# A change to a kernel

A Trainium2 kernel in raw Bass. Each change is traced through the code before it is run; then its result is given, and at the end why.

## The inputs

From the reference program:

~~~python
kernel_name = 'mk_conv_preact_d2_conv_nchw192_r2_4ca40f'
~~~

The reference program's inputs, by name, type and shape:

~~~text
x: float32 [4, 96, 128, 128]
L0_conv_ln_w: float32 [96]
L0_conv_ln_b: float32 [96]
L0_conv_q_w: float32 [96, 96]
L0_conv_q_dw: float32 [96, 1, 3, 3]
L0_conv_kv_w: float32 [48, 96]
L0_conv_kv_dw: float32 [48, 1, 3, 3]
L0_conv_proj_w: float32 [96, 96]
L0_conv_temperature: float32 [8, 1, 1]
L1_conv_w1: float32 [96, 96, 1, 1]
L1_conv_w3: float32 [96, 96, 3, 3]
L1_conv_w5: float32 [96, 96, 5, 5]
L1_conv_wd: float32 [96, 96, 3, 3]
L1_conv_wf: float32 [96, 384, 1, 1]
~~~

## The kernel

This version passes the check below. Parts that the changes do not touch are left out, as marked.

~~~python
from contextlib import ExitStack
import concourse.bass as bass
from concourse import mybir
def build_program(nc, x, ln_w, ln_b, q_w, q_dw, kv_w, kv_dw, proj_w, temperature, w1, w3, w5, wd, wf, out):
    f32, f16, bf16, i32 = mybir.dt.float32, mybir.dt.float16, mybir.dt.bfloat16, mybir.dt.int32
    ALU = mybir.AluOpType
    ACT = mybir.ActivationFunctionType
    AX = mybir.AxisListType
    B, C, H, W = x.shape
    P = 128
    HEADS, GROUPS = 8, 32
    CG = C // GROUPS
    KV = kv_w.shape[0]
    KC = KV // 2
    HD = C // HEADS
    CO = C + KV
    QK = C + KC
    EPS = 1e-5
    BANK = 512
    AR = BANK // W
    AT = H // AR
# ... lines 22 to 30 left out
    LR = 8
    LS = H // LR
    XL = LR * W // BANK
# ... lines 34 to 51 left out
    PARTS = ((0, 2 * RW, PART), (PART, PART + 3 * RW, BLK))
# ... lines 53 to 67 left out
    with ctx:
        def sb(name, shape, dt=f32):
            return ctx.enter_context(nc.sbuf_tensor(name, shape, dt))
        START = 12
# ... lines 72 to 75 left out
        def plain_sem(name):
            return ctx.enter_context(nc.semaphore(name))
        X = sb("X", [C, H * W])
        WORK = CO * H
        region = sb("region", [P, 26478])
# ... lines 81 to 103 left out
        small = sb("small", [P, 48])
        nsums = sb("nsums", [C, 2 * AT])
        epsc = sb("epsc", [P, 2])
        amask = sb("amask", [C, KC])
        tsums = sb("tsums", [C, 3 * (AT // 4) + 2])
        ps = ctx.enter_context(nc.psum_tensor("ps", [P, 8, BANK], f32))
        pq = region[:, 0:2 * AR * CO].rearrange("p (i r c) -> p i r c", i=2, r=AR)
        y1 = work[0:C, 0:AD * BANK].rearrange("p (i n) -> p i n", i=AD)
        sq = [t.rearrange("p (r c) -> p r c", r=AR) for t in (region[:, 1152:1152 + AR * C], work[:, 2048:2048 + AR * C])]
        vr, sd, rr = (work[:, a:a + AD * AR].rearrange("p (i r) -> p i r", i=AD) for a in (2432, 2448, 2464))
        stage = [work[0:C, j * BANK:(j + 1) * BANK] for j in range(3)]
        stats = work[0:C, 6180:6180 + AT * 6].rearrange("p (t s) -> p t s", s=6)
        junk = region[0:C, 0:2 * BANK].bitcast(bf16)
# ... lines 117 to 121 left out
        VPAIRS = H // VR
        EARLY = 2
        KEPT = VPAIRS - EARLY
        vs = [t.rearrange("p (r c) -> p r c", r=VR) for t in
              [region[:, GROUPS_QK * SLOT + k * VR * VP:GROUPS_QK * SLOT + (k + 1) * VR * VP] for k in range(3)] +
              [work[:, AT * P + k * VR * VP:AT * P + (k + 1) * VR * VP] for k in range(3)]]
        S = [work[:, a:a + VR * QK // 2].bitcast(f16).rearrange("p (r c) -> p r c", r=VR) for a in (0, 1024, 1984, 2944)]
        strip_at = lambda k: S[0] if k == 0 else S[1 + (k - 1) % 3]
        assert len(vs) == KEPT and GROUPS_QK * SLOT + 3 * VR * VP <= Q_AT + QK * H
        VBANK = (1, 2, 1, 2, 4, 5, 6, 7)
        Qf = region[:, Q_AT:WORK_AT]
        RING = SLOTS * BLK
        ring = lambda k: region[:, k * RING // 2:(k + 1) * RING // 2].bitcast(f16).rearrange("p (s e) -> p s e", e=BLK)
# ... lines 135 to 141 left out
        assert OB_AT + UR * W == 26478
        f32at = lambda a, n: region[0:C, a:a + n]
        ob = f32at(OB_AT, UR * W)
# ... lines 145 to 147 left out
        assert LOWF_AT + 5 * BLK // 2 <= PLNF_AT and 5 * NPT * PC <= 5 * BLK // 2 and (YF + 5) * RW <= 5 * BLK // 2
        def buffers(u):
            nb = 5 if u == 0 else unit_blocks(u)
            low_at, pln_at, y2_at, cs_at = (LOWF_AT, PLNF_AT, Y2F_AT, CSF_AT) if u == 0 else (LOW_AT, PLN_AT, Y2_AT, CSUM_AT)
            low = region[0:C, low_at:low_at + nb * BLK // 2].bitcast(f16).rearrange("p (k e) -> p k e", e=BLK)
# ... lines 153 to 168 left out
        rawdw = Qf[:, 7392:7392 + 9 * CO].rearrange("p (m d) -> p m d", d=3)
        turned = Qf[:, 5000:5000 + 3 * CO]
# ... lines 171 to 173 left out
        wT = Qf[0:C, 9000:9000 + CO]
        wTs = Qf[0:C, 9150:9150 + CO]
        lnbb = Qf[0:C, 9300:9300 + P]
        res = Qf[:, 9500:9500 + 3 * 43].rearrange("p (k i) -> p k i", k=3)
        onesr = Qf[0:1, 9700:9700 + P]
        dwrow = Qf[0:1, 13000:13000 + 9 * CO]
        center = Qf[0:C, 9900:9900 + C]
        ones = Qf[0:C, 10000:10000 + P]
        sqfold = Qf[0:C, 10400:10400 + 5 * 5 * C].rearrange("p (y n) -> p y n", y=5)
        tapsum = Qf[:, 10200:10200 + QK]
# ... lines 184 to 190 stand in the diff
        MEANX, VARX, SAX, SBIX, MG2 = 23, 24, 27, 28, 29
        OSCS = ((OSC, 1.0), (OSC_MHALF, -0.5), (OSC_MSIXTH, -1.0 / 6), (OSC_SIXTH, 1.0 / 6), (OSC_THIRD, 1.0 / 3),
                (OSC_THIRDS, 2.0 / 3), (OSC_HALF, 0.5))
        def pair(name):
            return [sem(name + "0"), sem(name + "1")]
        s_w = plain_sem("weights_loaded")
        s_first = [plain_sem("first_rows_loaded%d" % k) for k in range(LS)]
# ... lines 198 to 200 left out
        s_pool0 = plain_sem("constants_made")
        s_pt = plain_sem("setup_products")
        s_dv = plain_sem("setup_vector_steps")
        s_fold = plain_sem("setup_scalar_steps")
        s_fmax = plain_sem("folded_weights_squared")
        s_V = plain_sem("depthwise_taps_turned")
        s_spread = plain_sem("depthwise_taps_spread")
        s_taps = plain_sem("depthwise_taps_copied")
        s_split = plain_sem("weight_split_steps")
# ... lines 210 to 219 left out
        s_pq = sem("scaled_tile")
# ... lines 221 to 227 left out
        s_vs = sem("value_strips")
        s_g = sem("gram_products")
        s_gb = sem("gram_second_part_copied")
        s_vt = sem("value_strips_turned")
        s_vc = sem("value_strips_copied")
# ... lines 233 to 238 stand in the diff
        s_nsh = sem("next_shift")
        s_y2 = sem("normed_rows")
        s_fp = sem("first_unit_rows_by_pool")
        s_pl0 = sem("first_unit_rows_by_vector")
        s_fix = sem("first_unit_mean_returned")
# ... lines 244 to 257 left out
        s_acc = sem("output_steps")
        s_res = sem("residual_added")
        s_pre = sem("last_unit_residual_added")
        s_out = sem("output_written")
        NPL, NH, NL, NCV, NACC = 8, 8, 4, 5, 11
        NFP, NPL0 = 13, 9
# ... lines 264 to 276 stand in the diff
        N_MEAN2 = N_MBLK + 3
        N_VG2, N_AFF2 = N_MEAN2 + 7, N_MEAN2 + 9
        NST, NPST = N_AFF2, 7
        block = ctx.enter_context(nc.Block())
        class Steps:
            def __init__(self, s, base=0):
                self.s, self.base, self.n = s, base, 0
            def done(self, ins):
                ins.then_inc(self.s, 1)
                self.n += 1
            def value(self):
                return self.base + self.n
        def place_groups(queue, signal, dst, low, at, m, k, part):
            x, z, end = PARTS[part]
            last = z - x
            queue.dma_start(dst[64:96, :, x:z - 2], low[64:96, :, x + 2:z]).then_inc(signal, 16)
            queue.dma_start(lo[64:96, at:at + m, z:end], low[64:96, k:k + m, z:end]).then_inc(signal, 16)
            queue.dma_start(lo[96:P, at:at + m, z:end - 1], low[64:96, k:k + m, z + 1:end]).then_inc(signal, 16)
        def place_first(queue, b, part, tiles=True, groups=True):
            low = buffers(0)[1]
            x, end = PARTS[part][0], PARTS[part][2]
            signal = s_firstp[part]
            queue.wait_ge(s_l, b * UNITS * NL + 2 * part + 2 + START)
            if tiles:
                queue.dma_start(hi[C:P, 0:5, x:end], low[0:32, :, x:end]).then_inc(signal, 16)
                queue.dma_start(hi2[C:P, 0:5, x:end], low[32:64, :, x:end]).then_inc(signal, 16)
                queue.dma_start(lo[0:32, 0:5, x:end], low[64:96, :, x:end]).then_inc(s_firstlo[part], 16)
                queue.dma_start(lo[32:64, 0:5, x:end - 1], low[64:96, :, x + 1:end]).then_inc(s_firstlo[part], 16)
            if groups:
                place_groups(queue, s_firstlo[part], lo[:, 0:5], low, 0, BPU, 1, part)
        def copy_block(queue, i):
            at, to = 5 * i + BPU, 5 * (1 - i)
            for t, rows, x, end in ((hi, slice(0, P), 0, BLK), (hi2, slice(0, P), 0, BLK),
                                    (lo, slice(0, 64), 0, PART - 1), (lo, slice(0, 64), PART, BLK - 1),
                                    (lo, slice(64, 96), 0, 2 * RW - 2), (lo, slice(64, 96), PART, PART + 3 * RW - 2)):
                queue.dma_start(t[rows, to, x:end], t[rows, at, x:end]).then_inc(s_dup[i], 16)
        @block.sync
        def _(sync):
            loads = [
# ... lines 316 to 320 left out
                (dwrow[:, 9 * C:9 * CO], kv_dw.rearrange("(o c) u a b -> o (c u a b)", o=1)),
# ... lines 322 to 329 left out
            assert len(loads) == NLOADS
            for m in range(LS):
                sync.dma_start(X[:, m * LR * W:(m + 1) * LR * W],
                               x[0:1, :, m * LR:(m + 1) * LR, :].rearrange("o c h w -> (o c) (h w)")).then_inc(s_first[m], 16)
# ... lines 334 to 339 left out
            def place_weights():
# ... lines 341 to 352 left out
                assert len(places) == NPLACES
# ... lines 354 to 365 left out
            def write_out(b, u):
# ... lines 367 to 372 left out
                sync.dma_start(out[b:b + 1, :, rows, :].rearrange("o c h w -> (o c) (h w)"), ob[:, 0:r * W]).then_inc(s_out, 16)
# ... lines 374 to 399 left out
        def _(pool):
            n = [0]
            def link(ins):
                n[0] += 1
                ins.then_inc(s_pool0, 1)
                pool.wait_ge(s_pool0, n[0])
# ... lines 406 to 436 left out
            pool.wait_ge(s_dv, N_RES)
# ... lines 438 to 448 left out
            pool.wait_ge(s_dv, N_QKS)
            turning.done(pool.tensor_scalar(V[:, :, 0:3 * QK], V[:, :, 0:3 * QK], col(QKS, P), None, ALU.mult))
            assert turning.n == N_TURNED
            def split_weights():
# ... lines 453 to 456 left out
                pool.wait_ge(s_fold, N_COPIES + 6 + 5)
# ... lines 458 to 498 left out
            for b in range(B):
                def biased(t, i):
                    pool.wait_ge(s_pq, b * AT + t + 1 + START)
                    pool.tensor_tensor(Q[:, :, bass.ds(t * AR, AR)].rearrange("p c r -> p r c"), pq[:, i],
                                       cbias[:].unsqueeze(1).broadcast_to([P, AR, CO]), ALU.add).then_inc(s_q, 1)
# ... lines 504 to 511 left out
                def first_planes():
                    _, _, pln, yb, cs = buffers(0)
                    rows = X[:, 0:(4 * OR + OR) * W].rearrange("p (r j c) -> p r c j", j=HC, c=2)
                    taps = lambda t, c, count: rows[:, t + 1:t + 1 + 4 * OR, c] \
                        .rearrange("p (k t) j -> p k t j", t=OR)[:, :, 0:count]
                    slots = lambda x, end, c: pln[:, 1:5, x * RW:end * RW] \
                        .rearrange("p k (t c j) -> p k t c j", c=2, j=PC)[:, :, :, c, 1:1 + HC]
                    plane = lambda k, end, x: pln[:, k:end, x * RW:(x + 1) * RW]
                    twice = f32at(Y2F_AT + YF * RW, 4 * RW).rearrange("p (k e) -> p k e", k=4)
                    def done(n):
                        pool.wait_ge(s_fp, b * NFP + n + START)
                    def take(dst, a, d):
                        pool.tensor_tensor(dst, a, d, ALU.subtract).then_inc(s_fp, 1)
# ... lines 525 to 530 left out
                    done(3)
                    take(twice, plane(1, 5, 4), plane(1, 5, 3))
                    done(5)
                    take(plane(1, 5, 3), twice, plane(1, 5, 3))
                    for n in (8, 10):
                        for c in range(2):
                            take(slots(4, 5, c)[:, :, 0], slots(4, 5, c)[:, :, 0], taps(1, c, 1)[:, :, 0])
                        done(n)
# ... lines 539 to 542 left out
                def residual(u, r):
                    pool.wait_ge(s_acc, (b * UNITS + u + 1) * NACC + START)
                    pool.tensor_tensor(ob[:, 0:r * W], ob[:, 0:r * W], X[:, bass.ds(u * UR * W, r * W)], ALU.add).then_inc(s_res, 1)
                def differences(u, whole, half):
# ... lines 547 to 553 left out
                    pool.tensor_tensor(pln[:, :, (3 + half) * RW:(4 + half) * RW], at(2 + half), at(1 + half), ALU.subtract) \
# ... lines 555 to 571 left out
        def _(pe):
            setup = Steps(s_pt)
            mm, tr = nc.tensor.matmul, nc.tensor.transpose
            idc = ident[0:C, 0:C]
            pe.wait_ge(s_w, NLOADS * 16)
            pe.wait_ge(s_pool0, NPOOL)
            for k in range(3):
                mm(ps[:, 5 + k, 0:3 * CO], onesr, dwrow[:, 3 * CO * k:3 * CO * (k + 1)], start=True, stop=True).then_inc(s_spread, 1)
            setup.done(tr(ps[0:C, 0, 0:C], qw, idc))
            setup.done(tr(ps[0:C, 0, C:CO], kvw, ident[0:KV, 0:KV]))
# ... lines 582 to 591 stand in the diff
                    pe.wait_ge(s_taps, 3)
                if t == 20:
                    pe.wait_ge(s_fold, 1)
                dy, dx = divmod(t, 5)
                terms = [(k5[:, :, t], 2)]
                if 1 <= dy <= 3 and 1 <= dx <= 3:
                    terms.append((k3[:, :, (dy - 1) * 3 + dx - 1], 1))
                if dy % 2 == 0 and dx % 2 == 0:
                    terms.append((kd[:, :, dy // 2 * 3 + dx // 2], 3))
                if t == TAPS // 2:
                    terms.append((raw1, 0))
                for m, (w, br) in enumerate(terms):
                    last = mm(ps[0:C, (4 + t // 5) % 8, t % 5 * C:(t % 5 + 1) * C], w, wfT[:, br, :],
# ... lines 605 to 613 stand in the diff
            def group_mean(st, moment, ready, bank):
# ... lines 615 to 624 stand in the diff
                st = Steps(s_pst, N_PPRE + b * NPST)
                sv = N_PRE + b * NST
                with pe.Fori(0, AT // AD) as t4:
                    for i in range(AD):
                        n = b * AT + t4 * AD + i
                        pe.wait_ge(s_acc, (b * UNITS - 1) * NACC + (5, 9, 8, 0)[i] + START)
                        pe.wait_ge(s_y1, n + 1 + START)
                        pe.wait_ge(s_pq, n + 1 - AD + START)
                        for r in range(AR):
                            last = mm(ps[:, 2 * i + r // 2, r % 2 * 256:r % 2 * 256 + NP], y1[:, i, r * W:(r + 1) * W],
                                      proj[:], start=True, stop=True)
                        last.then_inc(s_pa, 1)
                pe.wait_ge(s_pq, b * AT + AT - AD + 1 + START)
                keep_warm(0, 16)
                def depthwise(k2, lows):
                    for i in range(2):
# ... lines 641 to 646 left out
                        for c in range(DC):
# ... lines 648 to 650 left out
                            o = ps[:, 4 + 2 * i + c // 3, c % 3 * H:(c % 3 + 1) * H]
                            src = Q[:, bass.ds((k2 * 2 + i) * DC + c, 1), :].rearrange("p o h -> p (o h)")
                            mm(o, T[:, i, 3 * c + 1, 0:W], src, start=True, stop=False)
                            mm(o[:, 1:H], T[:, i, 3 * c, 0:W], src[:, 0:H - 1], start=False, stop=False)
                            last = mm(o[:, 0:H - 1], T[:, i, 3 * c + 2, 0:W], src[:, 1:H], start=False, stop=True)
# ... lines 656 to 661 left out
                def turned_values(first, count):
                    for k in range(first, first + count):
# ... lines 664 to 671 left out
                def gram(k):
                    pe.wait_ge(s_S, b * VPAIRS + k + 1 + START)
                    for r in range(VR):
                        last = mm(ps[0:QK, 0, 0:2 * QK].rearrange("p (g e) -> p g e", g=GROUPS_QK),
# ... lines 676 to 679 left out
                group_mean(st, MEANX, sv + N_MEANN, 3)
                pe.wait_ge(s_qkl, (b + 1) * 2 * GROUPS_QK + START)
                for k in range(VPAIRS):
                    gram(k)
                    if k == VPAIRS // 2 - 1:
                        group_mean(st, VG, sv + N_VGN, 3)
# ... lines 686 to 689 left out
                st.done(mm(ps[0:C, 3, 0:KC], att[C:QK, 2 * P:2 * P + C], ident[C:QK, C:QK], start=True, stop=True))
                turned_values(EARLY + 1, 2)
                pe.wait_ge(s_st, sv + N_RNK + START)
                st.done(mm(ps[0:C, 0, 0:KC], att[C:QK, P:P + C], att[C:QK, P + C:P + QK], start=True, stop=True))
                turned_values(EARLY + 3, 2)
                pe.wait_ge(s_st, sv + N_ATT + START)
                st.done(mm(ps[:, 3, 0:C], att[0:C, 3 * P:4 * P], pT[:], start=True, stop=True))
# ... lines 697 to 699 left out
                for k in range(SETS):
                    if k == 1:
                        pe.wait_ge(s_vc, (b + 1) * VPAIRS + START)
                    for j in range(AR):
                        if k >= 2 and j % 2 == 0:
                            pe.wait_ge(s_x1, (b * SETS + k - 2) * 2 + j // 2 + 1 + START)
                        mm(ps[0:C, 4 * (k % 2) + j, :], mblk[VP * j:VP * (j + 1), :],
                           vT[VP * j:VP * (j + 1), k * BANK:(k + 1) * BANK], start=True, stop=True).then_inc(s_o, 1)
# ... lines 708 to 711 left out
                group_mean(st, VG, sv + N_VG2, 7)
                keep_warm(0, 22)
                def unit(u, i, k2, first, blocks, last_unit=False):
                    n = b * UNITS + u
                    at = 5 * i
                    for g, p in enumerate(POINTS):
                        bank = BANKS[2 if last_unit else i][g]
                        if g == 0:
                            if first:
# ... lines 721 to 738 left out
                        if first and g == 2:
                            pe.wait_ge(s_h, n * NH + 8 + START)
                            pe.wait_ge(s_firstp[1], (b + 1) * FIRSTP + START)
                        split, late = g == 0 or first and g == 2, []
                        for c, ck in enumerate((1, 2, 0)):
# ... lines 744 to 760 left out
                            if split and ck == 0:
                                if first:
# ... lines 763 to 765 left out
                                for at_, w, src in late:
                                    mm(at_, w, src, start=False, stop=True, skip_group_check=True)
                            for k, (w, src) in enumerate(steps):
# ... lines 769 to 771 left out
                                last = mm(o, w, src, start=k == 0, stop=k == len(steps) - 1, skip_group_check=split and ck > 0)
# ... lines 773 to 780 left out
                assert st.n == NPST
        @block.scalar
        def _(act):
            act.wait_ge(s_pool0, NPOOL)
            for k in range(3):
                act.wait_ge(s_spread, k + 1)
                act.activation(rawdw.rearrange("p m d -> p (m d)")[:, 3 * CO * k:3 * CO * (k + 1)], ps[:, 5 + k, 0:3 * CO],
                               ACT.Copy).then_inc(s_taps, 1)
            act.wait_ge(s_pt, 7)
# ... lines 790 to 810 stand in the diff
                act.wait_ge(s_l, b * UNITS * NL + START)
                act.wait_ge(s_xfirst, b * 2 * 16 + START)
                def normed(t, i):
                    act.wait_ge(s_pa, b * AT + t + 1 - AD + START)
                    act.activation(y1[:, i, :], X[:, bass.ds(t * BANK, BANK)], ACT.Identity,
                                   bias=col(SBIX), scale=col(SAX)).then_inc(s_y1, 1)
                def squares(t, i):
                    act.wait_ge(s_pa, b * AT + t + 1 + START)
                    act.wait_ge(s_vr, b * AT + t - 1 + START)
                    act.activation(sq[i % 2], ps[:, 2 * i:2 * i + 2, :].rearrange("p b (r c) -> p (b r) c", r=2)[:, :, CO:NP],
                                   ACT.Square, scale=float(C) ** -0.5).then_inc(s_sq, 1)
                def deviations(t, i):
                    act.wait_ge(s_vr, b * AT + t + 1 + START)
                    act.activation(sd[:, i, :], vr[:, i, :], ACT.Sqrt, bias=epsc[:, 0:1]).then_inc(s_sd, 1)
# ... lines 825 to 830 stand in the diff
                        squares(t4 * AD + i, i)
                        normed(t4 * AD + AD + i, i)
                        deviations(t4 * AD + i, i)
                with act.Fori(0, AT // AD - 2) as t4:
                    quad(t4)
                act.wait_ge(s_xlast, b * 16 + START)
# ... lines 837 to 840 left out
                if b < 1:
                    act.wait_ge(s_dv, N_WSC)
                    for k in range(5):
                        act.activation(folded[:, k], folded[:, k], ACT.Copy, scale=col(WSC)).then_inc(s_fold, 1)
                def evict(k2, i, values=False):
                    act.wait_ge(s_dw, b * DK + k2 * 2 + i + 1 + START)
                    if values:
                        act.activation(Q[:, bass.ds((k2 * 2 + i) * DC, DC), :].rearrange("p (k c) h -> p k (c h)", k=2),
                                       ps[:, 4 + 2 * i:6 + 2 * i, 0:3 * H], ACT.Copy).then_inc(s_qd, 1)
                        return
                    act.activation(HL[:, bass.ds(k2, 1), :, DC * i:DC * (i + 1)].rearrange("p o h (k c) -> p (o h) k c", k=2),
                                   ps[:, 4 + 2 * i:6 + 2 * i, 0:3 * H].rearrange("p k (c h) -> p h k c", c=3),
                                   ACT.Copy).then_inc(s_qd, 1)
                def next_sums(c, j, loads, first=False):
# ... lines 855 to 857 left out
                    total = act.activation(ps[0:C, 2 if j == 1 else 3, :], stage[j], ACT.Copy,
                                           accum_out=nsums[:, bass.ds(c, 1)])
                    if first:
                        total.then_inc(s_nsh, 1)
                        act.wait_ge(s_nsh, b * 2 + 1 + START)
                        act.activation(col(NSH), nsums[:, 0:1], ACT.Copy, scale=-1.0 / BANK).then_inc(s_nsh, 1)
                        act.wait_ge(s_nsh, b * 2 + 2 + START)
                    act.wait_ge(s_ns, b * AT + c + START)
                    act.activation(stage[j], stage[j], ACT.Square, bias=col(NSH),
                                   accum_out=nsums[:, bass.ds(AT + c, 1)]).then_inc(s_ns, 1)
                def pair_of(k2, count, first=False, values=False):
                    evict(k2, 0, values)
                    for j in range(count):
                        if j == 1:
                            evict(k2, 1, values)
                        next_sums(k2 * 3 + j, j, b * (11 if j < 2 else 10) + k2 + 1, first and j == 0)
# ... lines 874 to 882 left out
                def values(k):
                    if k >= KEPT:
                        act.wait_ge(s_vt, b * VPAIRS + k - KEPT + 1 + START)
                    act.activation(vs[k % KEPT][:, :, 0:KC].rearrange("p (r j) c -> p j r c", j=4),
                                   Q[:, QK:CO, k * VR:(k + 1) * VR].rearrange("p c (j r) -> p j r c", j=4),
                                   ACT.Copy).then_inc(s_vs, 1)
                def values_out(first, count):
                    for k in range(first, first + count):
                        act.wait_ge(s_vt, b * VPAIRS + k + 1 + START)
                        act.activation(vT[:, k * BANK:(k + 1) * BANK], ps[:, VBANK[k], :], ACT.Copy).then_inc(s_vc, 1)
                for k in range(KEPT):
                    values(k)
                deviation(N_PPRE + b * NPST + 2, 3)
# ... lines 896 to 900 left out
                act.activation(att[0:QK, 2 * P:2 * P + QK].rearrange("p (g e) -> p g e", e=GC),
                               ps[0:QK, 0, 0:2 * QK].rearrange("p (g e) -> p g e", e=2 * GC)[:, :, GC:], ACT.Copy).then_inc(s_gb, 1)
                act.wait_ge(s_st, sv + N_DIAG + START)
                act.activation(col(DIAG, QK), col(DIAG, QK), ACT.Sqrt).then_inc(s_sqrt, 1)
                act.activation(col(TMAX), epsc[0:C, 0:1], ACT.Exp)
                act.wait_ge(s_st, sv + N_NMX + START)
                act.activation(att[0:C, 2 * P + 32:2 * P + 32 + KC], att[0:C, 2 * P:2 * P + KC], ACT.Exp, bias=col(NMX),
                               accum_out=col(DEN)).then_inc(s_exp, 1)
                values_out(EARLY, KEPT)
                act.activation(col(SPARE), epsc[0:C, 0:1], ACT.Sqrt)
                def squared(k, half, parts, n):
                    width = 4 * BANK // parts
                    act.wait_ge(s_xs, b * (SETS + 2) + n + START)
                    act.activation(junk[:, 0:width], X[:, bass.ds(k * 4 * BANK + half * width, width)], ACT.Square,
                                   bias=col(MEAN), scale=-1.0, accum_out=tsums[:, bass.ds(2 * SETS + n, 1)]).then_inc(s_xs, 1)
# ... lines 916 to 927 left out
                act.activation(one, one, ACT.Identity, bias=col(MG2)).then_inc(s_fix, 1)
                deviation(N_PPRE + b * NPST + 7, 7, 1)
                def rows_normed(u, whole):
                    y2 = buffers(whole)[3]
                    r = YR if whole < UNITS - 1 else LASTR - 1
                    act.activation(y2[:, 0:r].rearrange("p r (c j) -> p r c j", c=2)[:, :, :, 1:1 + HC],
                                   X[:, bass.ds((u * UR + 1) * W, r * W)].rearrange("p (r j c) -> p r c j", j=HC, c=2),
                                   ACT.Identity, bias=col(SBI), scale=col(SA)).then_inc(s_y2, 1)
                def highs(u, i, whole, midway):
# ... lines 937 to 939 left out
                    def copied(part, done):
                        x, z, end = PARTS[part]
                        act.wait_ge(s_h, n * NH + done + START)
                        act.activation(hi2[0:C, a:e, x:z], hi[0:C, a:e, x:z], ACT.Copy).then_inc(s_h, 1)
                        act.activation(hi2[0:C, a:e, z:end], hi[0:C, a:e, z:end], ACT.Copy).then_inc(s_h, 1)
                    def plain(dst, part):
                        x, z, end = PARTS[part]
                        src = pln[:, :, 3 * RW:PLAIN] if part == 0 else pln[:, :, 0:3 * RW]
                        act.activation(dst[0:C, a:e, x:z], src, ACT.Copy, scale=1.0 if whole else col(SA)).then_inc(s_h, 1)
                    def sums(dst, part):
                        x, z, end = PARTS[part]
                        src = cs[part]
                        act.activation(dst[0:C, a:e, z:end], src, ACT.Copy, scale=1.0 if whole else col(SA)).then_inc(s_h, 1)
# ... lines 953 to 982 left out
                def first_point(u, i, blocks):
# ... lines 984 to 987 left out
                    act.activation(acc[:, 1, :, 0:blocks * HC],
                                   ps[0:C, bank:bank + 2, :].rearrange("p b n -> p (b n)")[:, 0:3 * KCOL]
                                   .rearrange("p (c n) -> p c n", c=3)[:, :, 0:blocks * HC],
                                   ACT.Copy, scale=col(OSC_MHALF)).then_inc(s_t1, 1)
# ... lines 992 to 1018 left out
                first_point(UNITS - 1, 0, LASTB)
        @block.vector
        def _(dve):
            v = nc.vector
            setup = Steps(s_dv)
            def link(steps, ins):
# ... lines 1025 to 1034 stand in the diff
            dve.wait_ge(s_pt, 7)
            link(setup, v.tensor_copy(wT, ps[0:C, 0, 0:CO]))
            link(setup, v.tensor_copy(wfT.rearrange("p b c -> p (b c)"), ps[0:C, 1, 0:4 * C]))
            link(setup, v.tensor_scalar(wTs, wT, col(LNW), None, ALU.mult))
            link(setup, v.tensor_scalar(lnbb, ident[0:C, :], 0.0, col(LNB), ALU.mult, ALU.add))
            link(setup, v.memset(ones, 1.0))
            link(setup, v.tensor_reduce(col(WMAX), wTs, AX.X, ALU.max, apply_absolute_value=True))
            assert setup.n == N_BOUND
            for k in range(3):
                link(setup, v.tensor_reduce(small[:, RES0 + k:RES0 + k + 1], res[:, k, :], AX.X, ALU.add))
            assert setup.n == N_RES
            statistics(3, 6)
            dve.wait_ge(s_taps, 3)
            link(setup, v.tensor_reduce(tapsum, rawdw[:, 0:3 * QK, :].rearrange("p (c m) d -> p c (m d)", m=3), AX.X, ALU.add,
                                        apply_absolute_value=True))
            link(setup, v.tensor_reduce(col(TMAX, P), tapsum, AX.X, ALU.max))
            dve.wait_ge(s_fold, N_COPIES)
            link(setup, v.tensor_reduce(col(BMAX, P), cbias[:], AX.X, ALU.max, apply_absolute_value=True))
            link(setup, v.scalar_tensor_tensor(col(BMAX, P), ps[:, 3, CO:CO + 1], 10.0, col(BMAX, P), ALU.mult, ALU.add))
            link(setup, v.tensor_scalar(col(BMAX, P), col(BMAX, P), col(TMAX, P), 1e-10, ALU.mult, ALU.max))
            link(setup, v.tensor_scalar(col(BMAX, P).bitcast(i32), col(BMAX, P).bitcast(i32), 0x7F800000, None, ALU.bitwise_and))
# ... lines 1056 to 1067 stand in the diff
                link(st, v.tensor_tensor(col(DEV), col(MEANX), col(MG), ALU.subtract))
                link(st, v.scalar_tensor_tensor(col(VG), col(DEV), col(DEV), col(var), ALU.mult, spread))
            def affine(st, root):
                dve.wait_ge(s_sqrt, root + START)
                link(st, v.reciprocal(col(SAX), col(RSTD)))
                link(st, v.scalar_tensor_tensor(col(SBIX), col(MG), -1.0, col(SAX), ALU.mult, ALU.mult))
            def moments(st, source, mean, shift):
                link(st, v.tensor_reduce(col(SUM), source, AX.X, ALU.add))
                link(st, v.tensor_scalar(col(SHIFT), col(SUM), -1.0 / (H * W) if shift == MEAN else 1.0 / (H * W), col(shift),
                                         ALU.mult, ALU.add))
                link(st, v.tensor_scalar(col(mean), col(SUM), 1.0 / (H * W), None, ALU.mult))
            def squares_of(st, source):
                link(st, v.tensor_reduce(col(SQ), source[:, AT:], AX.X, ALU.add))
# ... lines 1081 to 1092 stand in the diff
            link(setup, v.tensor_scalar(col(WSC), col(WSC), WTOP, None, ALU.mult))
            assert setup.n == N_WSC
            for at, factor in OSCS:
                link(setup, v.tensor_scalar(col(at), col(POW), factor / (WTOP * YSCALE), None, ALU.mult))
            link(setup, v.tensor_tensor(col(CLAMP, P), col(QKS, P), col(QKS, P), ALU.mult))
            link(setup, v.tensor_scalar(col(CLAMP, P), col(CLAMP, P), 1e-24, None, ALU.mult))
            for b in range(B):
                sv = N_PRE + b * NST
                st = Steps(s_st, sv + START)
                pst = N_PPRE + b * NPST
                def variances(t, i):
                    dve.wait_ge(s_sq, b * AT + t + 1 + START)
                    v.tensor_reduce(vr[:, i, :], sq[i % 2], AX.X, ALU.add).then_inc(s_vr, 1)
                def scaled(t, i, last=False):
# ... lines 1107 to 1110 left out
                    if last:
                        for r in range(AR):
                            step = v.scalar_tensor_tensor(Q[:, :, t * AR + r:t * AR + r + 1].rearrange("p c o -> p (c o)"),
                                                          ps[:, 2 * i + r // 2, r % 2 * 256:r % 2 * 256 + CO],
# ... lines 1115 to 1118 left out
                    v.tensor_tensor(pq[:, i % 2], ps[:, 2 * i:2 * i + 2, :].rearrange("p b (r c) -> p (b r) c", r=2)[:, :, 0:CO],
                                    rr[:, i, :].unsqueeze(2).broadcast_to([P, AR, CO]), ALU.mult).then_inc(s_pq, 1)
                link(st, v.tensor_copy(col(MEAN), col(MEANX)))
                assert st.n == N_KEPT
# ... lines 1123 to 1144 left out
                def low_parts(k2, i):
# ... lines 1146 to 1148 left out
                    v.tensor_tensor(part(GC), ps[:, 4 + 2 * i:6 + 2 * i, 0:3 * H].rearrange("p k (c h) -> p h k c", c=3), part(0),
                                    ALU.subtract).then_inc(s_qkl, 1)
# ... lines 1151 to 1166 left out
                moments(st, nsums[:, 0:AT], MEANX, NSH)
                assert st.n == N_MEANN
# ... lines 1169 to 1214 left out
                with dve.Fori(0, SETS // 2) as k2:
                    for k in range(2):
                        for j in range(2):
# ... lines 1218 to 1220 left out
                            v.scalar_tensor_tensor(xt, ps[0:C, 4 * k + 2 * j:4 * k + 2 * j + 2, :].rearrange("p t w -> p (t w)"),
                                                   1.0, xt, ALU.mult, ALU.add,
                                                   accum_out=tsums[:, bass.ds((k2 * 2 + k) * 2 + j, 1)]).then_inc(s_x1, 1)
# ... lines 1224 to 1227 left out
                def first_block_rows():
                    dve.wait_ge(s_fp, b * NFP + 4 + START)
                    v.tensor_scalar(yb.rearrange("p r (c j) -> p r c j", c=2)[:, 2:, :, 1:1 + HC],
                                    X[:, 0:OR * W].rearrange("p (r j c) -> p r c j", j=HC, c=2),
                                    col(MG), None, ALU.subtract).then_inc(s_pl0, 1)
                    first_done(1)
                    own = yb.rearrange("p r e -> p (r e)")
                    v.tensor_tensor(plane0(0, 3, 5), own[:, 2 * RW:4 * RW], own[:, RW:3 * RW], ALU.subtract).then_inc(s_pl0, 1)
# ... lines 1236 to 1246 left out
                def second_part_edge():
                    own = yb.rearrange("p r e -> p (r e)")
                    v.tensor_tensor(plane0(0, 0, 3), own[:, 2 * RW:], own[:, 0:3 * RW], ALU.subtract).then_inc(s_pl0, 1)
# ... lines 1250 to 1282 left out
                def planes(u, whole):
# ... lines 1284 to 1288 left out
                    done = lambda k: dve.wait_ge(s_pl, (later(b, u) - 1) * NPL + k + START)
# ... lines 1290 to 1296 left out
                    def wide(steps=1):
                        v.tensor_tensor(pln[:, :, 0:3 * RW], at(2, 3), at(0, 3), ALU.subtract).then_inc(s_pl, steps)
                    def narrow():
                        v.tensor_tensor(pln[:, :, 3 * RW:PLAIN], at(2, 2), at(1, 2), ALU.subtract).then_inc(s_pl, 1)
# ... lines 1301 to 1323 left out
                def lows(u, i, k2, whole, part=None):
# ... lines 1325 to 1334 left out
                    def low_of(x, end, src):
                        if whole == 0:
                            v.scalar_tensor_tensor(low[:, :, x:end], src, col(SA), hi[0:C, a:e, x:end],
                                                   ALU.mult, ALU.subtract).then_inc(s_l, 1)
                            return
                        v.tensor_tensor(low[:, :, x:end], src, hi[0:C, a:e, x:end], ALU.subtract).then_inc(s_l, 1)
                    def plain(part, high):
                        x, z, end = PARTS[part]
                        dve.wait_ge(s_h, n * NH + high + START)
                        low_of(x, z, pln[:, :, 3 * RW:PLAIN] if part == 0 else pln[:, :, 0:3 * RW])
                    def sums(part, high):
                        x, z, end = PARTS[part]
# ... lines 1347 to 1452 left out
~~~

## The check

Each version is built for the chip and then run in the instruction-level simulator with its race detector on. The run must end, and the outputs must be finite and agree with the reference within bounds. A version can fail by a data race, a semaphore race, a deadlock, NaN or inf, wrong values, a read of memory that it has not written, or a refusal by the build. The simulator fills memory that was never written with NaN and refuses most reads of bytes that still belong to an earlier tile. The race detector takes semaphore waits and drains, with what follows from them, as order. Queue order serves between TensorE's matmuls and transposes, except in the row-tile case below; on another engine it does not order a compute instruction's write after an earlier compute instruction's read, whatever the distance. It also counts as data races, when nothing orders them, two engines on one PSUM bank and 32-partition quadrant, reads included; two matmuls from different row tiles of one tiling mode into one bank and quadrant; and two Pool instructions in which different Q7 cores both read or both write the same 16 partitions, the cores being counted from each operand's start partition. A wait on an engine's compute instruction covers its earlier compute instructions. Most reads of SBUF or PSUM bytes last written under another tensor's name are refused, padding included.

## Change 1, to the kernel above

~~~diff
--- before.py
+++ after.py
@@ -184,7 +184,7 @@
         def col(i, n=C):
             return small[0:n, i:i + 1]
         LNW, LNB, TEMP, MEAN, VAR, MG, DEV, VG, RSTD, SA, SBI, AMAX, POW, WSC, OSC, DIAG, RN, NMX, DEN, RDEN, RES0 = range(21)
-        GMAX, FMAX = 25, 26
+        GMAX = 25
         SUM, SQ, SHIFT, SPARE, MEAN2, NSH = 31, 32, 33, 34, 35, 36
         OSC_MHALF, OSC_MSIXTH, OSC_SIXTH, OSC_THIRD, OSC_THIRDS, OSC_HALF = range(37, 43)
         QKS, CLAMP, WMAX, TMAX, BMAX = 43, 44, 45, 46, 47
@@ -233,6 +233,7 @@
         s_o = sem("attention_tile")
         s_x1 = sem("x1_tile")
         s_bn = sem("tile_statistics")
+        s_fsum = plain_sem("first_image_pieces_summed")
         s_xs = sem("x1_tile_sums")
         s_nl = [sem("next_rows_staged%d" % j) for j in range(3)]
         s_ns = sem("next_rows_summed")
@@ -264,13 +265,15 @@
         later = lambda b, u: b * (UNITS - 1) + u
         s_wt = plain_sem("weights_placed")
         NLOADS = 13
-        N_BOUND, N_RES, N_QKS, N_AMAX, N_WSC = 6, 9, 17, 19, 22
+        N_BOUND, N_RES, N_QKS, N_AMAX, N_WSC = 6, 9, 17, 22, 25
         N_COPIES = 4
         N_TURNED = 3 * (3 + 2) + 1
         N_SPLIT = 12 + NRT * 6 + 2
         NPOOL = 18
-        N_MEAN, N_VG, N_AFF = 1, 4, 6
-        N_PRE, N_PPRE = 6, 2
+        N_MEAN, N_VG, N_AFF = 3, 10, 12
+        N_PRE, N_PPRE = 12, 2
+        SUMMED = (6, 7, 8)
+        TAKEN = [m for m in range(LS) if m not in SUMMED]
         N_KEPT, N_MEANN, N_VGN, N_AFFN = 1, 4, 10, 12
         N_DIAG, N_RNK, N_NMX, N_ATT, N_MBLK = (N_AFFN + k for k in (3, 6, 11, 13, 14))
         SETS = AT // 4
@@ -582,10 +585,7 @@
             setup.done(tr(ps[0:C, 0, CO:NP], pw, idc))
             for k in range(4):
                 setup.done(tr(ps[0:C, 1, k * C:(k + 1) * C], rawf[:, k * C:(k + 1) * C], idc))
-            pe.wait_ge(s_dv, N_BOUND)
-            setup.done(mm(ps[0:C, 2, 0:CO], center, wTs, start=True, stop=True))
-            setup.done(mm(ps[:, 3, 0:CO], lnbb, wT, start=True, stop=True))
-            setup.done(mm(ps[:, 3, CO:CO + 1], ones, col(WMAX), start=True, stop=True))
+            pe.wait_ge(s_dv, 2)
             k3, k5, kd = (a.rearrange("m (c t) -> m c t", c=C) for a in (raw3, raw5, rawd))
             for t in range(TAPS):
                 if t == 5:
@@ -605,9 +605,11 @@
                               start=m == 0, stop=m == len(terms) - 1)
                 if t % 5 == 4:
                     setup.done(last)
-            pe.wait_ge(s_fmax, 5)
-            pe.wait_ge(s_fold, N_COPIES + 5)
-            setup.done(mm(ps[0:C, 2, 0:5], ones[:, 0:C], small[0:C, FMAX:FMAX + 5], start=True, stop=True))
+                if t == 4:
+                    pe.wait_ge(s_dv, N_BOUND)
+                    setup.done(mm(ps[0:C, 2, 0:CO], center, wTs, start=True, stop=True))
+                    setup.done(mm(ps[:, 3, 0:CO], lnbb, wT, start=True, stop=True))
+                    setup.done(mm(ps[:, 3, CO:CO + 1], ones, col(WMAX), start=True, stop=True))
             def keep_warm(bank, count):
                 for _ in range(count):
                     mm(ps[:, bank, 0:P], ident[:], ident[:], start=True, stop=True)
@@ -615,10 +617,14 @@
                 pe.wait_ge(s_st, ready + START)
                 st.done(mm(ps[0:C, bank, 0:1], gmean[:], col(moment), start=True, stop=True))
             st = Steps(s_pst)
-            keep_warm(0, 4)
-            group_mean(st, MEANX, N_MEAN, 7)
-            keep_warm(0, 2)
-            group_mean(st, VG, N_VG, 7)
+            pe.wait_ge(s_fold, N_COPIES)
+            keep_warm(2, 4)
+            group_mean(st, MEANX, N_MEAN, 1)
+            keep_warm(2, 2)
+            group_mean(st, VG, N_VG, 1)
+            pe.wait_ge(s_fmax, 5)
+            pe.wait_ge(s_fold, N_COPIES + 5)
+            setup.done(mm(ps[0:C, 2, 0:5], ones[:, 0:C], tsums[:, 6:11], start=True, stop=True))
             keep_warm(0, 6)
             assert st.n == N_PPRE
             for b in range(B):
@@ -790,21 +796,35 @@
             act.wait_ge(s_dv, 1)
             act.activation(pT[:], ps[0:C, 0, CO:NP], ACT.Copy).then_inc(s_fold, 1)
             act.activation(proj[:, CO:NP], center, ACT.Copy).then_inc(s_fold, 1)
-            act.wait_ge(s_pt, 10)
+            act.wait_ge(s_pt, 11)
             act.activation(proj[:, 0:CO], ps[0:C, 2, 0:CO], ACT.Copy).then_inc(s_fold, 1)
             act.activation(cbias[:], ps[:, 3, 0:CO], ACT.Copy).then_inc(s_fold, 1)
+            def summed(j):
+                piece = X[:, SUMMED[j] * LR * W:(SUMMED[j] + 1) * LR * W]
+                unused = region[0:C, 0:LR * W]
+                act.wait_ge(s_first[SUMMED[j]], 16)
+                if j:
+                    act.wait_ge(s_fsum, 2 * j + 1)
+                act.activation(unused, piece, ACT.Copy, accum_out=tsums[:, j:j + 1]).then_inc(s_fsum, 1)
+                if j == 0:
+                    act.wait_ge(s_fsum, 1)
+                    act.activation(col(NSH), tsums[:, 0:1], ACT.Copy, scale=-1.0 / (LR * W)).then_inc(s_fsum, 1)
+                act.wait_ge(s_fsum, 2 * j + 2)
+                act.activation(unused, piece, ACT.Square, bias=col(NSH), accum_out=tsums[:, 3 + j:4 + j]).then_inc(s_fsum, 1)
+            summed(0)
             for k in range(5):
-                act.wait_ge(s_pt, 11 + k)
+                if k in (2, 3):
+                    summed(k - 1)
+                act.wait_ge(s_pt, 11 + k if k else 8)
                 act.activation(folded[:, k], ps[0:C, (4 + k) % 8, 0:5 * C], ACT.Copy).then_inc(s_fold, 1)
                 act.activation(sqfold[:, k], ps[0:C, (4 + k) % 8, 0:5 * C], ACT.Square,
-                               accum_out=small[0:C, FMAX + k:FMAX + k + 1]).then_inc(s_fmax, 1)
-            act.wait_ge(s_dv, N_AMAX)
-            act.activation(col(GMAX), col(AMAX), ACT.Sqrt).then_inc(s_fold, 1)
+                               accum_out=tsums[:, 6 + k:7 + k]).then_inc(s_fmax, 1)
+            act.activation(col(SPARE), epsc[0:C, 0:1], ACT.Sqrt)
             def deviation(products, bank, scaled=0):
                 act.wait_ge(s_pst, products + START)
                 act.activation(col(RSTD), ps[0:C, bank, 0:1], ACT.Sqrt, bias=epsc[0:C, scaled:scaled + 1],
                                scale=(1.0, YSCALE ** -2)[scaled]).then_inc(s_sqrt, 1)
-            deviation(N_PPRE, 7)
+            deviation(N_PPRE, 1)
             for b in range(B):
                 sv = N_PRE + b * NST
                 act.wait_ge(s_st, sv + START)
@@ -825,6 +845,9 @@
                 with act.Fori(0, 1) as t4:
                     for i in range(AD):
                         normed(t4 * AD + i, i)
+                if b < 1:
+                    act.wait_ge(s_dv, N_AMAX)
+                    act.activation(col(GMAX), col(AMAX), ACT.Sqrt).then_inc(s_fold, 1)
                 act.wait_ge(s_x, b * (UNITS - 3) * 16 + START)
                 def quad(t4):
                     for i in range(AD):
@@ -1025,10 +1048,11 @@
                 steps.done(ins)
                 dve.wait_ge(steps.s, steps.value())
             def statistics(first, end):
-                for m in range(first, end):
+                for k in range(first, end):
+                    m = TAKEN[k]
                     dve.wait_ge(s_first[m], 16)
-                    for t in range(m * XL, m * XL + XL):
-                        v.bn_stats(stats[:, t, :], X[:, t * BANK:(t + 1) * BANK]).then_inc(s_bn, 1)
+                    for t in range(XL):
+                        v.bn_stats(stats[:, k * XL + t, :], X[:, (m * XL + t) * BANK:(m * XL + t + 1) * BANK]).then_inc(s_bn, 1)
             statistics(0, 3)
             dve.wait_ge(s_w, NLOADS * 16)
             dve.wait_ge(s_pool0, NPOOL)
@@ -1056,12 +1080,7 @@
             link(setup, v.reciprocal(col(QKS, P), col(BMAX, P)))
             link(setup, v.tensor_scalar(col(QKS, P), col(QKS, P), 16384.0, None, ALU.mult))
             assert setup.n == N_QKS
-            statistics(6, LS - 1)
-            dve.wait_ge(s_pt, 16)
-            link(setup, v.tensor_reduce(col(AMAX), ps[0:C, 2, 0:5], AX.X, ALU.add))
-            link(setup, v.tensor_scalar(col(AMAX), col(AMAX), 1e-30, None, ALU.max))
-            assert setup.n == N_AMAX
-            statistics(LS - 1, LS)
+            statistics(6, len(TAKEN))
             def spread_of(st, product, bank, var, spread):
                 dve.wait_ge(s_pst, product + START)
                 link(st, v.tensor_copy(col(MG), ps[0:C, bank, 0:1]))
@@ -1081,12 +1100,27 @@
                 link(st, v.tensor_scalar(col(VAR), col(SQ), 1.0 / (H * W), None, ALU.mult))
                 link(st, v.scalar_tensor_tensor(col(VAR), col(SHIFT), col(SHIFT), col(VAR), ALU.mult, ALU.subtract))
             st = Steps(s_st, START)
-            dve.wait_ge(s_bn, AT + START)
-            v.memset(col(MG), 0.0)
-            link(st, v.bn_aggr(small[0:C, MEANX:MEANX + 2], stats.rearrange("p t s -> p (t s)")))
-            spread_of(st, 1, 7, VARX, ALU.add)
+            share = len(TAKEN) / LS
+            dve.wait_ge(s_fsum, 2 * len(SUMMED) + 1)
+            link(setup, v.tensor_reduce(col(SUM), tsums[:, 0:3], AX.X, ALU.add))
+            link(setup, v.tensor_reduce(col(SQ), tsums[:, 3:6], AX.X, ALU.add))
+            link(setup, v.tensor_scalar(small[0:C, SUM:SUM + 2], small[0:C, SUM:SUM + 2], 1.0 / (H * W), None, ALU.mult))
+            dve.wait_ge(s_bn, len(TAKEN) * XL + START)
+            link(st, v.bn_aggr(small[0:C, MEANX:MEANX + 2], stats[:, 0:len(TAKEN) * XL].rearrange("p t s -> p (t s)")))
+            link(st, v.tensor_tensor(col(DEV), col(MEANX), col(NSH), ALU.add))
+            link(st, v.scalar_tensor_tensor(col(MEANX), col(MEANX), share, col(SUM), ALU.mult, ALU.add))
+            assert st.n == N_MEAN
+            link(st, v.scalar_tensor_tensor(col(VARX), col(DEV), col(DEV), col(VARX), ALU.mult, ALU.add))
+            link(st, v.scalar_tensor_tensor(col(VARX), col(VARX), share, col(SQ), ALU.mult, ALU.add))
+            link(st, v.tensor_tensor(col(SHIFT), col(MEANX), col(NSH), ALU.add))
+            link(st, v.scalar_tensor_tensor(col(VARX), col(SHIFT), col(SHIFT), col(VARX), ALU.mult, ALU.subtract))
+            spread_of(st, 1, 1, VARX, ALU.subtract)
             affine(st, 1)
             assert st.n == N_PRE
+            dve.wait_ge(s_pt, 16)
+            link(setup, v.tensor_reduce(col(AMAX), ps[0:C, 2, 0:5], AX.X, ALU.add))
+            link(setup, v.tensor_scalar(col(AMAX), col(AMAX), 1e-30, None, ALU.max))
+            assert setup.n == N_AMAX
             dve.wait_ge(s_fold, N_COPIES + 6)
             link(setup, v.tensor_scalar(col(POW).bitcast(i32), col(GMAX).bitcast(i32), 0x7F800000, None, ALU.bitwise_and))
             link(setup, v.reciprocal(col(WSC), col(POW)))
~~~

### Trace

1. Hunks in order.
 - `FMAX` goes; `GMAX = 25` stays.
 - `s_fsum` is added as a plain semaphore.
 - Constants: `N_AMAX` 22, `N_WSC` 25, `N_MEAN` 3, `N_VG` 10, `N_AFF` 12, `N_PRE` 12; `SUMMED` and `TAKEN` are new.
 - TensorE: the three setup products (banks 2, 3) move behind t == 4, and the loop waits on `s_dv` 2.
 - TensorE: the `FMAX` product moves behind the group means, which go to bank 1; the warm-up goes to bank 2.
 - ScalarE: `summed` writes `region[0:C, 0:LR*W]`, `tsums` 0 to 5 and `NSH`; the squares accumulate in `tsums` 6 to 10; `s_pt` waits are renumbered; the first `deviation` reads bank 1.
 - ScalarE: the `GMAX` step moves behind the first four `normed`.
 - VectorE: `statistics` takes a list, the moments are merged, and the `AMAX` steps move behind `affine`.

2. `s_dv` count. wT, wfT, wTs, lnbb, ones and WMAX make 6; three residuals make 9; QKS ends at 17. The three new setup links give 20, the two AMAX links 22, the POW/WSC steps 25. The asserts agree. `pe.wait_ge(s_dv, 2)` covers the copy of `wfT`, and the raw weights were already waited for.

3. `s_st` count. bn_aggr 1, DEV 2, MEANX 3 = `N_MEAN`. Four steps reach 7, `spread_of` adds MG, DEV and VG for 10 = `N_VG`, and `affine` adds two for 12 = `N_PRE`. This agrees.

4. `s_pt` count. Transposes reach 7. t = 4 gives 8, the three products 9, 10, 11. t = 9, 14, 19, 24 give 12 to 15, and the last product 16. ScalarE waits 8 for k = 0 and 12 to 15 for k = 1 to 4, and 11 before copying banks 2 and 3. The read of `ps[:, 3, CO:CO + 1]` on VectorE waits for `s_fold` 4, which follows `s_pt` 11. Closed.

5. `s_fsum`. j = 0: increments to 1, wait 1, NSH 2, wait 2, square 3. j = 1: wait 3, 4, wait 4, 5. j = 2: wait 5, 6, wait 6, 7. VectorE waits for 2*3+1 = 7. One engine increments, and all writes into `unused` are separated by waits. `tsums` has 3*8+2 = 26 columns for AT = 32, so column 10 fits. Which setup data lies in `region` 0 to 1023 is set in left-out lines; nothing printed conflicts.

6. Values. The layout (8 banks, two per tile of AR = 4 rows) gives W = 128, XL = 2, LS = 16, and `TAKEN` has 13 pieces, 26 stats tiles; share = 13/16. With s = -NSH, VARX becomes share*(var + (mean - s)^2) + SQ/N, then SHIFT^2 minus that, which is minus the variance. `spread_of(..., ALU.subtract)` turns DEV^2 - VARX into DEV^2 + variance. The algebra closes. SUM and SQ sit at 31 and 32, adjacent as the joint scaling needs.

7. Could a cycle of waits arise? The waits inside ScalarE's pieces are for loads and its own `s_fsum`, and the pieces stand behind `s_pt` 11 to 13; TensorE at t = 4 needs `s_dv` 6, which needs loads and `s_pt` 7; t = 20 needs `s_fold` 1. The group means need `s_fsum` 7, reached before k = 3 is copied. The `s_fold` 9 wait needs products through 15, all issued earlier. `s_fold` 10 (GMAX) needs `N_AMAX`, which needs `s_pt` 16. No cycle.

8. Bank 1 and the warm-up. VectorE's read of bank 1 (wfT) precedes `s_dv` 2. `keep_warm(2, 4)` waits for `s_fold` 4, which covers the copy of bank 2 into `proj`. The VG product waits for `s_st` 10, past the MG copy. `keep_warm(0, 6)` comes behind `s_fmax` 5 and `s_fold` 9, so bank 0's readers are done. Bank 1 in the main loop's tile 0 waits for `s_y1`, issued by ScalarE after its own bank 1 read. Closed.

9. Bank 2 after the last setup product. VectorE now does, behind `affine`:
 `dve.wait_ge(s_pt, 16)`, `v.tensor_reduce(col(AMAX), ps[0:C, 2, 0:5], ...)`.
 What keeps TensorE from overwriting bank 2 first? The main loop writes `ps[:, 2 * i + r // 2, ...]`, so i = 1 writes banks 2 and 3, columns from 0. For b = 0, n = 1 its waits are:
 - `s_acc` ≥ -11 + 9 + START, that is 10 against the base of 12: already met.
 - `s_y1` ≥ 2 + START.
 - `s_pq` ≥ 2 - 4 + START = 10: already met.
 Only `s_y1` orders anything.

10. Who supplies `s_y1` 2? ScalarE's `normed(1, 1)`, in the first `Fori(0, 1)`. Its waits: `s_st` ≥ 12 + START, which `affine`'s last step meets before VectorE reaches the AMAX read; `s_l`, `s_xfirst` and `s_pa`, all at or below base for b = 0. The wait `act.wait_ge(s_dv, N_AMAX)` now stands after these four `normed`. In the old order it stood before `deviation`, so every `s_y1` increment came after the AMAX read. That edge has gone.

11. Is there another edge? TensorE's waits after the `s_pt` 16 product: none before the loop, since `keep_warm(0, 6)` has no wait. Tile 0 waits for `s_y1` 1 only. `s_pq` first binds at n = 4, after tiles 1 to 3. VectorE's increments visible to TensorE up to n = 1 stop at `s_st` 12, before the read. So the VectorE read of `ps[0:C, 2, 0:5]` and the TensorE write into bank 2, same quadrants and same columns, have nothing between them. The Trainium skill's PSUM page makes a VectorE read beside a TensorE write in one bank and quadrant a collision that needs a semaphore. In time the reduce probably runs earlier than two 512-column activations, so values may well come out right, but the detector counts order between these two engines only by waits and drains, with what follows from them.

12. Other places: bank 3's VectorE read (BMAX) precedes `affine`, hence `s_st` 12, and closes. GMAX, the `s_fold` numbering (4 + 5 + 1 = 10) and POW's wait agree.

13. Weighing: counts, algebra and deadlock close. The missing edge between the AMAX read of bank 2 and tile 1's matmul exists on every schedule, since it rests on order and not on timing. The forecast is a data race on PSUM bank 2.

Verdict before the run: it fails with a data race (chance of passing: 8 in 100).

### Result

The version failed with a data race.

~~~text
PsumBankConflict: PSUM bank conflict (core 0): PE WRITE(ps) and the earlier DVE READ(ps) both use PSUM bank 2, partitions 0-31, and nothing orders them: the earlier instruction is DVE instruction #59 and engine PE is only synchronized with DVE instructions through #58.
Prior Instruction I-11363 : DVE TensorReduce wait:S[setup_products]>=16 out=[dt.float32@small_set+11:[[48, 96], [1, 1]]] in=[dt.float32@ps_set+1024:[[4096, 96], [1, 5]]] op=AluOpType.add axis=AxisListType.X  update:S[setup_vector_steps]++1
Current Instruction I-1875 :  PE Matmult wait:S[scaled_tile]>=R[PE_tmp_1872] out=[dt.float32@ps_set+1024:[[4096, 128], [1, 240]]] in=[dt.float32@proj_set:[[240, 96], [1, 240]], dt.float32@region_set+20480:[[26478, 96], [1, 128]]] start_tensor_calc=True stop_tensor_calc=True tile_size=(128, 128) tile_position=(0, 0) 
~~~

## Trying a fix

Steps 9 to 11 found this fault. DVE instruction #59 is the `AMAX` reduce of `ps[0:C, 2, 0:5]`. PE knows DVE only through #58, and its bank 2 write of 240 columns waits only for `scaled_tile`. PE must wait for `N_AMAX` before the tile loop.

~~~diff
--- before.py
+++ after.py
@@ -627,4 +627,5 @@
             setup.done(mm(ps[0:C, 2, 0:5], ones[:, 0:C], tsums[:, 6:11], start=True, stop=True))
             keep_warm(0, 6)
+            pe.wait_ge(s_dv, N_AMAX)
             assert st.n == N_PPRE
             for b in range(B):
~~~

`s_dv` reaches 22 after the reduce and the maximum, so every tile product follows the bank 2 read. No cycle arises: VectorE needs `s_pt` 16, both group means and ScalarE's first `deviation`, and none of these waits for a tile product. The warm-up in bank 0 stays in front of the wait. No count changes. The remaining risk is a later fault, for instance in left-out users of `region`, that the stopped run did not reach. Chance of passing: 87 in 100.

The patched version passed the check.

The run confirms that the added wait closes the race in the simulator; the patched version was not run on a chip. It cures the fault. `N_AMAX` is 22 and the reduce is increment 21, so the wait also covers the maximum, one small step more than needed. It also holds tile 0, which writes only banks 0 and 1, behind both steps, though the fault needed the wait only before tile 1. The cause says the write "waits only for `scaled_tile`"; tile 1 also waits for `s_acc` and for `s_y1` at 14.

## Why change 1 failed

The deciding rule is on the Trainium skill's PSUM page: two engines on one bank and quadrant need a semaphore between them.

Two things protected the read before the change. The AMAX steps preceded the VectorE steps whose `s_st` values `group_mean` awaits, and ScalarE waited for `N_AMAX` before any `normed`.

On a chip an overlap raises an error and corrupts the read, and an earlier write changes AMAX. The reduce likely finishes first, but nothing guarantees it.

The trace in hindsight. The forecast was right, and steps 9 to 11 decided it. Step 10 names only ScalarE's old `N_AMAX` wait; the old VectorE order before the `s_st` steps protected the read as well. Step 5 rested on left-out lines for what else `region` holds during setup. The patched version, which changes only the TensorE wait, settles that doubt for the check, along with the deadlock, moment algebra and bank 1 questions of steps 6 to 8. The trace named no second fault.

To carry over. When a PSUM read is moved later on its engine, recheck the next writer of that bank: find the increment it waits for and confirm that it comes after the read in its new place, since waits that used to cover the read may now stop one instruction short.
